# A change to a kernel

A Trainium2 kernel in Tile. Each change is traced through the code before it is run; then its result is given, and at the end why.

## The inputs

From the reference program:

~~~python
kernel_name = 'mk_decoder_postln_d4_seqx_r4_3a42c5'
~~~

The reference program's inputs, by name, type and shape:

~~~text
x: float32 [2, 1024, 256]
ctx_768: float32 [2, 154, 192]
mask_BxS2_bk0: bool [2, 154]
L0_attn_keys: float32 [4, 512, 256]
L0_attn_values: float32 [4, 512, 256]
L0_attn_attn_mask: bool [4, 512]
L0_attn_mu_r: float32 [256]
L0_attn_mu_k: float32 [256]
L0_attn_mu_v: float32 [256]
L0_attn_mu_g: float32 [256]
L0_attn_mu_a: float32 [256]
L0_attn_mu_d: float32 [256]
L0_attn_dA: float32 [256, 64]
L0_attn_dB: float32 [64, 256]
L0_attn_db: float32 [256]
L0_attn_aA: float32 [256, 64]
L0_attn_aB: float32 [64, 256]
L0_attn_ab: float32 [256]
L0_attn_gA: float32 [256, 64]
L0_attn_gB: float32 [64, 256]
L0_attn_rW1: float32 [256, 307]
L0_attn_rb1: float32 [307]
L0_attn_rW2: float32 [307, 256]
L0_attn_rb2: float32 [256]
L0_attn_kW1: float32 [256, 307]
L0_attn_kb1: float32 [307]
L0_attn_kW2: float32 [307, 256]
L0_attn_kb2: float32 [256]
L0_attn_vW1: float32 [256, 307]
L0_attn_vb1: float32 [307]
L0_attn_vW2: float32 [307, 256]
L0_attn_vb2: float32 [256]
L0_attn_oW1: float32 [256, 307]
L0_attn_ob1: float32 [307]
L0_attn_oW2: float32 [307, 256]
L0_attn_ob2: float32 [256]
L0_attn_rem_mult: float32 [256]
L0_attn_iclr_mix: float32 [256]
L0_attn_bonus_mult: float32 [256]
L0_attn_ln_g: float32 [256]
L0_attn_ln_b: float32 [256]
L0_xattn_wq: float32 [256, 256]
L0_xattn_bq: float32 [256]
L0_xattn_wk: float32 [192, 256]
L0_xattn_bk: float32 [256]
L0_xattn_wv: float32 [192, 256]
L0_xattn_bv: float32 [256]
L0_xattn_wo: float32 [256, 256]
L0_xattn_bo: float32 [256]
L0_ffn_rms_weight: float32 [256]
L0_ffn_gate_w: float32 [8, 256]
L0_ffn_w1: float32 [8, 896, 256]
L0_ffn_w2: float32 [8, 256, 896]
L0_ffn_w3: float32 [8, 896, 256]
L1_attn_Wq: float32 [256, 256]
L1_attn_Wkv: float32 [256, 512]
L1_attn_q_g: float32 [16]
L1_attn_q_b: float32 [16]
L1_attn_k_g: float32 [16]
L1_attn_k_b: float32 [16]
L1_attn_Wwin: float32 [256, 32]
L1_attn_bwin: float32 [32]
L1_attn_Wout: float32 [256, 256]
L1_xattn_Wq: float32 [256, 256]
L1_xattn_bq: float32 [256]
L1_xattn_Wk: float32 [192, 256]
L1_xattn_bk: float32 [256]
L1_xattn_Wv: float32 [192, 256]
L1_xattn_bv: float32 [256]
L1_xattn_Wo: float32 [256, 256]
L1_xattn_bo: float32 [256]
L1_ffn_w1: float32 [1024, 256]
L1_ffn_b1: float32 [1024]
L1_ffn_w2: float32 [256, 1024]
L1_ffn_b2: float32 [256]
L2_attn_q_w: float32 [256, 256]
L2_attn_kv_w: float32 [32, 256]
L2_attn_proj_w: float32 [256, 256]
L2_attn_proj_b: float32 [256]
L2_xattn_Wq: float32 [256, 256]
L2_xattn_bq: float32 [256]
L2_xattn_Wk: float32 [192, 256]
L2_xattn_bk: float32 [256]
L2_xattn_Wv: float32 [192, 256]
L2_xattn_bv: float32 [256]
L2_ffn_rW1: float32 [256, 1024]
L2_ffn_rb1: float32 [1024]
L2_ffn_rW2: float32 [1024, 1024]
L2_ffn_rb2: float32 [1024]
L2_ffn_rW3: float32 [1024, 8]
L2_ffn_rb3: float32 [8]
L2_ffn_eW1: float32 [8, 256, 1024]
L2_ffn_eb1: float32 [8, 1024]
L2_ffn_eW2: float32 [8, 1024, 256]
L2_ffn_eb2: float32 [8, 256]
L3_attn_Wq: float32 [256, 256]
L3_attn_Wkv: float32 [128, 256]
L3_attn_Wproj: float32 [256, 256]
L3_xattn_ln_x_g: float32 [192]
L3_xattn_ln_x_b: float32 [192]
L3_xattn_ln_l_g: float32 [256]
L3_xattn_ln_l_b: float32 [256]
L3_xattn_qn_g: float32 [64]
L3_xattn_kn_g: float32 [64]
L3_xattn_Wq: float32 [256, 256]
L3_xattn_Wkv: float32 [512, 192]
L3_xattn_Wlkv: float32 [512, 256]
L3_xattn_Wo: float32 [256, 256]
L3_xattn_bo: float32 [256]
L3_ffn_W1: float32 [1024, 256]
L3_ffn_b1: float32 [1024]
L3_ffn_W2: float32 [256, 1024]
L3_ffn_b2: float32 [256]
~~~

## The kernel

This version passes the check below. Parts that the changes do not touch are left out, as marked.

~~~python
from contextlib import ExitStack
import numpy as np
import concourse.bass as bass
import concourse.tile as tile
from concourse import mybir
from concourse._compat import with_exitstack
F = mybir.dt.float32
BF = mybir.dt.bfloat16
U8 = mybir.dt.uint8
I32 = mybir.dt.int32
AF = mybir.ActivationFunctionType
ALU = mybir.AluOpType
AX = mybir.AxisListType
B, S, D = 2, 1024, 256
T = B * S
NT = T // 128
TPB = S // 128
SK, DC = 154, 192
KH = SK // 2
H, HD = 16, 16
NCH = -(-H * SK // 128)
E0 = 307
NE = 8
CAP = 160
CH = CAP // 2
# ... lines 26 to 57 left out
ROWS, NROW = _offsets(_rows(), lambda n: n)
# ... lines 59 to 62 left out
def _constants():
# ... lines 64 to 74 left out
    parts = {
# ... lines 76 to 137 left out
class Decoder:
    def __init__(self, ctx, tc, ins, out):
        self.tc, self.nc, self.ins, self.out = tc, tc.nc, ins, out
# ... lines 141 to 160 left out
        self.ident = self.k("ident")
        self.ones_row = self.k("ones")[0:1, :]
        self.flip = 0
    def k(self, name):
        w = dict(_CONST)[name]
        return self.cst[:, CST[name]:CST[name] + w]
# ... lines 167 to 169 left out
    def pa(self):
        return self.psa.tile([128, 512], F, name="pa")
    def pt(self):
        return self.pst.tile([128, 512], F, name="pt")
    def po(self):
        return self.pso.tile([128, 512], F, name="po")
    def copy(self, dst, src):
        self.flip ^= 1
        if self.flip:
            self.nc.scalar.copy(dst, src)
        else:
            self.nc.vector.tensor_copy(dst, src)
    def mm(self, out, pairs):
        n = len(pairs)
        for i, (l, r) in enumerate(pairs):
            self.nc.tensor.matmul(out, l, r, start=(i == 0), stop=(i == n - 1))
    def row_pair(self, row, m=128):
        return (self.ones_row[:, :m], row)
# ... lines 188 to 215 left out
        ps = self.pt()
# ... lines 217 to 235 left out
    def residual(self, i, ps):
        self.nc.vector.tensor_tensor(self.x[:, i], self.x[:, i], ps, ALU.add)
        self.stats(i)
    def stats(self, i):
        self.nc.vector.bn_stats(self.st[:, i], self.x[:, i])
        self.nc.vector.bn_aggr(self.mv[:, i], self.st[:, i])
# ... lines 242 to 279 left out
    def l0_attn(self, w, after_loads):
        nc, tc = self.nc, self.tc
        self.make_xT()
        with ExitStack() as cx:
            dram = cx.enter_context(tc.tile_pool(name="l0dram", bufs=1, space=bass.MemoryType.DRAM))
            scr = {}
            with tc.tile_pool(name="l0a", bufs=2) as p:
# ... lines 287 to 358 left out
        nc.scalar.activation(by_chunk(dec), cum, AF.Exp, scale=LD)
        nc.scalar.activation(by_chunk(inv), cum, AF.Exp, scale=-LD)
        nc.scalar.activation(sg, sg, AF.Exp, scale=LD)
# ... lines 362 to 385 left out
    def l0_scan(self, w, scr, cx):
# ... lines 387 to 395 left out
        for s in range(TPB):
# ... lines 397 to 411 left out
            for j in range(4):
                u, a = divmod(j, 2)
                A, AB = slice(64 * a, 64 * a + C), slice(64 * a, 64 * a + 64)
                for g in chains:
                    b, c = g
                    X = S4[g][:, j]
# ... lines 418 to 430 left out
                    add = p.tile([128, 128], F, name="add", bufs=4)
# ... lines 432 to 456 left out
        xm = p.tile([128, 2, B, 128], F, name="xg", bufs=1)
# ... lines 458 to 475 left out
        gate = p.tile([128, 2, B, 128], F, name="xg", bufs=1)
# ... lines 477 to 499 left out
    def masked_heads(self, dst, src, n):
        sh = [128, 8, n]
        self.nc.gpsimd.tensor_tensor(dst, src.unsqueeze(1).to_broadcast(sh),
                                     self.k("hmask").unsqueeze(2).to_broadcast(sh), ALU.mult)
    def xattn(self, w, after_loads, layer, clip):
# ... lines 505 to 507 left out
        with ExitStack() as cx:
            dram = cx.enter_context(tc.tile_pool(name="xadram", bufs=1, space=bass.MemoryType.DRAM))
            p1 = cx.enter_context(tc.tile_pool(name="xa1", bufs=1))
# ... lines 511 to 519 left out
            for i in range(NT):
# ... lines 521 to 538 left out
                flat = e.rearrange("p h k -> p (h k)")
# ... lines 540 to 569 left out
        ps = self.po()
        self.mm(ps[:, :D], [(oT[:, c], wo[:, c]) for c in range(2)] + ([self.row_pair(bo)] if bo is not None else []))
        self.residual(i, ps[:, :D])
    def top2(self, p, lg):
        nc = self.nc
        sh = [128, NT, NE]
        bc = lambda a: a.unsqueeze(2).to_broadcast(sh)
        desc = self.k("desc").unsqueeze(1).to_broadcast(sh)
# ... lines 578 to 598 left out
        m1, h1, m2, h2 = res
        return m1, m2, h1, h2
    def weigh(self, p, m1, m2, h1, h2):
        nc = self.nc
        sh = [128, NT, NE]
        cw = p.tile(sh, F, name="cw")
        t = p.tile(sh, F, name="t2t")
        nc.vector.tensor_tensor(cw, h1, m1.unsqueeze(2).to_broadcast(sh), ALU.mult)
        nc.vector.tensor_tensor(t, h2, m2.unsqueeze(2).to_broadcast(sh), ALU.mult)
        nc.vector.tensor_tensor(cw, cw, t, ALU.add)
        return cw
# ... lines 610 to 612 left out
    IF = 896
    def load_l0_ffn(self):
        s = self.slot()
        return {"gate": self.load(s, self.ins["L0f_gate"])}
    def l0_ffn(self, w, after_loads):
        nc, tc = self.nc, self.tc
        NB, NC = self.NB, self.IF // 128
        with ExitStack() as cx:
            dram = cx.enter_context(tc.tile_pool(name="f0dram", bufs=1, space=bass.MemoryType.DRAM))
            p1 = cx.enter_context(tc.tile_pool(name="f01", bufs=1))
            p = cx.enter_context(tc.tile_pool(name="f0", bufs=3))
            hd = dram.tile([T, D], F, name="hd")
            yd = dram.tile([2 * T + 128, D], F, name="yd")
# ... lines 626 to 630 left out
            for i in range(NT):
# ... lines 632 to 637 left out
                pl = self.po()
                self.mm(pl[:, :NE], [(self.xt(c, i), w["gate"][:, c]) for c in range(2)])
                self.copy(lg[:, i], pl[:, :NE])
                nc.gpsimd.tensor_tensor(self.x[:, i], self.x[:, i], self.x[:, i], ALU.add)
            m1, m2, h1, h2 = self.top2(p1, lg)
            with tc.tile_pool(name="f0b", bufs=1) as pb:
                widx, gidx, sidx = self.l0_blocks(pb, h1, h2)
                idx = p1.tile([128, 3, NB], I32, name="idx")
                for a, s in enumerate((widx, gidx, sidx)):
                    nc.vector.tensor_copy(idx[:, a], s)
            tot = p1.tile([128, NT], F, name="mtot")
            nc.vector.tensor_tensor(tot, m1, m2, ALU.add)
            nc.vector.reciprocal(tot, tot)
            nc.vector.tensor_tensor(m1, m1, tot, ALU.mult)
            nc.vector.tensor_tensor(m2, m2, tot, ALU.mult)
            after_loads()
            at = lambda a, j: bass.IndirectOffsetOnAxis(ap=idx[:, a, j:j + 1], axis=0)
            with tc.tile_pool(name="f0w", bufs=4) as pw:
                ready, hids = {}, {}
                def fetch(j):
                    wt = pw.tile([128, SLOT], F, name="ew")
                    nc.gpsimd.indirect_dma_start(wt, None, self.ins["L0f_w"], at(0, j))
                    xg = pw.tile([128, D], F, name="xg")
                    nc.gpsimd.indirect_dma_start(xg, None, hd[:, :], at(1, j))
                    ready[j] = wt, xg
# ... lines 663 to 668 left out
                def up(j):
                    wt, _, xgT = ready[j]
                    half = self.IF * 2
                    hid = p.tile([128, NC, 128], F, name="hid")
                    for m0, m1_ in ((0, 4), (4, NC)):
                        pa, pg = self.pa(), self.pa()
                        n = (m1_ - m0) * 128
                        for m in range(m0, m1_):
                            o = (m - m0) * 128
# ... lines 678 to 683 left out
                        nc.vector.tensor_tensor(hid[:, m0:m1_].rearrange("p m t -> p (m t)"), a[:, :n], pg[:, :n], ALU.mult)
                    hids[j] = hid
                def down(j):
                    wt, hid = ready.pop(j)[0], hids.pop(j)
                    w2 = wt[:, 4 * self.IF:].rearrange("p (m d) -> p m d", d=D)
                    ps = self.po()
                    self.mm(ps[:, :D], [(hid[:, m], w2[:, m]) for m in range(NC)])
                    y = p.tile([128, D], F, name="y")
                    nc.scalar.copy(y, ps[:, :D])
                    nc.gpsimd.indirect_dma_start(yd[:, :], at(2, j), y, None)
                for j in range(3):
                    fetch(j)
                turn(0)
                for j in range(NB + 1):
                    if j + 3 < NB:
                        fetch(j + 3)
                    if j < NB:
                        up(j)
                        if j + 1 < NB:
# ... lines 703 to 722 stand in the diff
        w["bwin"] = self.rows(s, "L1_attn_bwin", 32)
        w["gain"] = self.rows_all(s, "L1_attn_q_g", 32)
        w["bias"] = self.rows_all(s, "L1_attn_q_b", 32)
        return w
    def l1_attn(self, w, after_loads):
        nc, tc = self.nc, self.tc
        after_loads()
        self.make_xT()
        W = 17
        PADS = S + W - 1
        with ExitStack() as cx:
            dram = cx.enter_context(tc.tile_pool(name="w1dram", bufs=1, space=bass.MemoryType.DRAM))
            p1 = cx.enter_context(tc.tile_pool(name="w1a", bufs=1))
            kd = [dram.tile([PADS, D], F, name=f"kd{b}") for b in range(B)]
            vd = [dram.tile([PADS, D], F, name=f"vd{b}") for b in range(B)]
            q = p1.tile([128, NT, D], F, name="q")
            pen = p1.tile([128, NT, W, H], F, name="pen")
            with tc.tile_pool(name="w1b", bufs=2) as p, tc.tile_pool(name="w1c", bufs=1) as pb:
                zero = pb.tile([8, D], F, name="zero")
                nc.vector.memset(zero, 0.0)
                for b in range(B):
                    for t in (kd[b], vd[b]):
                        nc.sync.dma_start(t[0:8], zero)
                        nc.sync.dma_start(t[8 + S:16 + S], zero)
                kk = pb.tile([128, NT, D], F, name="kk")
                mean = pb.tile([128, NT, 2, H], F, name="mean")
                var = pb.tile([128, NT, 2, H], F, name="var")
                wp = pb.tile([128, NT, 2, H], F, name="wp")
                heads = lambda a: a.rearrange("p (h d) -> p h d", h=H)
                for i in range(NT):
                    b, r = divmod(i, TPB)
                    for n, dst, cols in (("Wq", q[:, i], 0), ("Wkv", kk[:, i], 0), ("Wkv", None, D), ("Wwin", None, 0)):
                        ps = self.pa()
                        if n == "Wwin":
                            self.mm(ps[:, :32], [(self.xt(c, i), w[n][:, c]) for c in range(2)] + [self.row_pair(w["bwin"])])
# ... lines 758 to 766 left out
                    for a, src in enumerate((q[:, i], kk[:, i])):
                        nc.vector.tensor_reduce(mean[:, i, a], heads(src), AX.X, ALU.add)
                        nc.vector.tensor_scalar(mean[:, i, a], mean[:, i, a], 1.0 / HD, None, ALU.mult)
                        nc.vector.tensor_tensor(heads(src), heads(src),
                                                mean[:, i, a].unsqueeze(2).to_broadcast([128, H, HD]), ALU.subtract)
                        sq = p.tile([128, D], F, name="sq")
                        nc.gpsimd.tensor_tensor(sq, src, src, ALU.mult)
                        nc.vector.tensor_reduce(var[:, i, a], heads(sq), AX.X, ALU.add)
                nc.scalar.activation(var, var, AF.Sqrt, scale=1.0 / HD, bias=self.eps5)
# ... lines 776 to 779 left out
                sh = [128, W, H]
                for i in range(NT):
                    for a, src in enumerate((q[:, i], kk[:, i])):
                        s3 = heads(src)
                        s3h = [128, H, HD]
                        nc.vector.tensor_tensor(s3, s3, var[:, i, a].unsqueeze(2).to_broadcast(s3h), ALU.mult)
                        for t, op in (("gain", ALU.mult), ("bias", ALU.add)):
                            nc.gpsimd.tensor_tensor(s3, s3, w[t][:, a * HD:(a + 1) * HD].unsqueeze(1).to_broadcast(s3h), op)
                    b, r = divmod(i, TPB)
                    nc.sync.dma_start(kd[b][8 + r * 128:136 + r * 128], kk[:, i])
                    nc.vector.tensor_tensor(pen[:, i], wp[:, i, 0].unsqueeze(1).to_broadcast(sh),
                                            self.k("rel").unsqueeze(2).to_broadcast(sh), ALU.subtract)
                    nc.gpsimd.tensor_tensor(pen[:, i], pen[:, i], wp[:, i, 1].unsqueeze(1).to_broadcast(sh), ALU.mult)
                    nc.scalar.activation(pen[:, i], pen[:, i], AF.Sigmoid, scale=-1.0)
            with tc.tile_pool(name="w1d", bufs=2) as p:
                sh = [128, W, H]
                for i in range(NT):
                    b, r = divmod(i, TPB)
                    win = {}
                    for n, t in (("k", kd[b]), ("v", vd[b])):
                        win[n] = p.tile([128, W, H, HD], F, name="win_" + n, bufs=2 if n == "k" else 1)
                        src = bass.AP(tensor=t.tensor, offset=t.offset + r * 128 * D, ap=[[D, 128], [1, W * D]])
                        nc.sync.dma_start(win[n].rearrange("p w h d -> p (w h d)"), src)
                    k3 = win["k"].rearrange("p w h d -> p w (h d)")
                    nc.vector.tensor_tensor(k3, k3, q[:, i].unsqueeze(1).to_broadcast([128, W, D]), ALU.mult)
                    s = p.tile([128, W, H], F, name="s")
                    nc.vector.tensor_reduce(s, win["k"], AX.X, ALU.add)
# ... lines 807 to 811 left out
                    nc.vector.tensor_reduce(mx, by_head, AX.X, ALU.max)
# ... lines 813 to 833 left out
        nc.vector.tensor_reduce(r, w, AX.X, ALU.add, apply_absolute_value=True)
        ps = self.po()
# ... lines 836 to 861 left out
    def l1_ffn(self, w, after_loads):
# ... lines 863 to 865 left out
        with ExitStack() as cx:
            p1 = cx.enter_context(tc.tile_pool(name="b1p", bufs=1))
# ... lines 868 to 878 left out
            for g in range(4):
# ... lines 880 to 901 left out
                for k in range(4):
# ... lines 903 to 907 left out
                    for m in range(2):
                        pt = self.pt()
# ... lines 910 to 913 left out
                    nc.gpsimd.tensor_tensor(self.x[:, i], self.x[:, i], w["b2"], ALU.add)
# ... lines 915 to 923 left out
    def l2_attn(self, w, after_loads):
# ... lines 925 to 927 left out
        W = 64
        with ExitStack() as cx:
            p1 = cx.enter_context(tc.tile_pool(name="la1", bufs=1))
# ... lines 931 to 938 left out
            for a in range(2):
                rows = slice(a * W, (a + 1) * W)
                self.copy(v[rows, :, a, 0:HD], ps[rows].rearrange("p (k d) -> p k d", d=HD))
                nc.gpsimd.memset(v[rows, :, a, HD:HD + 1], 1.0)
            kT = p1.tile([128, T], F, name="kT")
            for t0 in range(0, T, 512):
                ps = self.pa()
                self.mm(ps, [(w["k"][:, c], self.xT[:, c, t0:t0 + 512]) for c in range(2)])
                self.copy(kT[:, t0:t0 + 512], ps)
            qT = p1.tile([128, 2, T], F, name="qT")
            self.features(qT, w["q"], None, None)
            for i in range(NT):
# ... lines 951 to 953 left out
                for c in range(2):
# ... lines 955 to 960 left out
                    nc.vector.tensor_reduce(mx, s3, AX.X, ALU.max)
                    e = p.tile([128, 8, W], F, name="e")
                    nc.vector.tensor_tensor(e, s3, mx.unsqueeze(2).to_broadcast([128, 8, W]), ALU.subtract)
                    nc.scalar.activation(e, e, AF.Exp, scale=0.25)
                    pt = self.pt()
                    for h in range(4):
                        nc.tensor.transpose(pt[:, h * 128:(h + 1) * 128], e[:, 2 * h:2 * h + 2], self.ident)
                    self.copy(eT[:, c * 4:c * 4 + 4], pt.rearrange("p (h t) -> p h t", h=4))
                av = self.po()
# ... lines 970 to 974 left out
    def load_l2_xattn(self):
        s = self.slot()
        w = {m: self.load(s, self.ins[f"L2x_w{m}"], 128 if m == "q" else 96) for m in "qkv"}
        w["bv"] = self.rows(s, "L2_xattn_bv", D)
        return w
    def l2_xattn(self, w, after_loads):
# ... lines 981 to 983 left out
        with ExitStack() as cx:
            p1 = cx.enter_context(tc.tile_pool(name="lx1", bufs=1))
            p = cx.enter_context(tc.tile_pool(name="lx", bufs=2))
# ... lines 987 to 989 left out
            for b in range(B):
                for c in range(2):
                    ps = self.pa()
                    o = b * SK + c * KH
                    self.mm(ps[:KH, :D], [(self.ctxT[:, k, o:o + KH], w["v"][:96, k]) for k in range(2)]
                            + [self.row_pair(w["bv"], KH)])
                    self.copy(v[:, b, c], ps[:KH, :D])
            qT = p1.tile([128, 2, T], F, name="qT")
            self.features(qT, w["q"], AF.Identity, "L2_xattn_bq")
            for i in range(NT):
                b = i // TPB
# ... lines 1001 to 1004 left out
                nc.vector.tensor_reduce(mx, ps[:, :SK], AX.X, ALU.max)
                nc.vector.tensor_scalar(mx, mx, -1.0 / 16.0, None, ALU.mult)
                e = p.tile([128, SK], F, name="e")
                nc.scalar.activation(e, ps[:, :SK], AF.Exp, bias=mx, scale=1.0 / 16.0, accum_out=rs)
                nc.vector.reciprocal(rs, rs)
                pt = self.pt()
                for k in range(2):
                    nc.tensor.transpose(pt[:KH, k * 128:(k + 1) * 128], e[:, k * KH:(k + 1) * KH], self.ident)
                eT = p.tile([KH, 2, 128], F, name="eT")
                self.copy(eT, pt[:KH, 0:256].rearrange("p (k t) -> p k t", k=2))
                av = self.po()
                self.mm(av[:, :D], [(eT[:, k], v[:, b, k]) for k in range(2)])
                nc.vector.scalar_tensor_tensor(self.x[:, i], av[:, :D], rs, self.x[:, i], ALU.mult, ALU.add)
                self.stats(i)
    def load_l2_ffn(self):
        i = self.ins
        s = self.slot()
        w = {"rW1": self.load(s, i["L2f_rW1"]), "rW3": self.load(s, i["L2f_rW3"])}
        a = self.load(s, i["L2f_rW2"][:384])
        w["rb3"] = self.rows(s, "L2_ffn_rb3", NE)
        s = self.slot()
        b = self.load(s, i["L2f_rW2"][384:])
        w["rW2"] = [a[:, k] for k in range(3)] + [b[:, k] for k in range(5)]
        return w
    def load_expert2(self, e):
# ... lines 1030 to 1044 stand in the diff
                    cols = slice(g * 512, (g + 1) * 512)
                    ha = p.tile([128, MC, 512], F, name="ha")
                    hb = p.tile([128, MC, 512], F, name="hb")
                    for m in range(MC):
                        ps = self.pa()
                        self.mm(ps, [(w["rW1"][:, c, m * 128:(m + 1) * 128], self.xT[:, c, cols]) for c in range(2)])
                        nc.scalar.activation(ha[:, m], ps, AF.Relu, bias=self.col("L2_ffn_rb1", m))
                    for m in range(MC):
                        ps = self.pa()
                        self.mm(ps, [(w["rW2"][k][:, m * 128:(m + 1) * 128], ha[:, k]) for k in range(MC)])
                        nc.scalar.activation(hb[:, m], ps, AF.Relu, bias=self.col("L2_ffn_rb2", m))
                    for k in range(4):
                        ps = self.po()
                        self.mm(ps[:, :NE], [(hb[:, m, k * 128:(k + 1) * 128], w["rW3"][:, m]) for m in range(MC)]
                                + [self.row_pair(w["rb3"])])
# ... lines 1060 to 1132 stand in the diff
    def l3_attn(self, w, after_loads):
        nc, tc = self.nc, self.tc
        after_loads()
        self.make_xT()
        NH = 20
        with ExitStack() as cx:
            p1 = cx.enter_context(tc.tile_pool(name="r1", bufs=1))
            p = cx.enter_context(tc.tile_pool(name="r2", bufs=2))
            qT = p1.tile([128, 2, T], F, name="qT")
            kT = p1.tile([128, 2, T], F, name="kT")
            v = p1.tile([128, NT, 4, HD + 1], F, name="v")
            nc.gpsimd.memset(v, 1.0)
            table = lambda n, r: self.k(n)[:, r * HD:(r + 1) * HD].unsqueeze(1)
            for i in range(NT):
                r = i % TPB
# ... lines 1148 to 1151 left out
                nc.scalar.copy(qk.rearrange("p h d -> p (h d)"), ps[:, :NH * HD])
                nc.scalar.copy(v[:, i, :, 0:HD], ps[:, NH * HD:NH * HD + 64].rearrange("p (h d) -> p h d", h=4))
# ... lines 1154 to 1156 left out
                nc.vector.tensor_reduce(n, t, AX.X, ALU.add)
# ... lines 1158 to 1161 left out
                nc.vector.tensor_tensor(qk, qk, n.unsqueeze(2).to_broadcast([128, NH, HD]), ALU.mult)
# ... lines 1163 to 1168 left out
                nc.gpsimd.tensor_copy(kr, qk[:, 16:20].unsqueeze(2).to_broadcast([128, 4, 4, HD]))
                cols = slice(i * 128, (i + 1) * 128)
                self.copy(qT[:, :, cols], self.transpose_pair(qk[:, 0:16].rearrange("p h d -> p (h d)")))
                self.copy(kT[:, :, cols], self.transpose_pair(kr.rearrange("p a b d -> p (a b d)")))
            old = None
            for i in range(NT):
                r = i % TPB
# ... lines 1176 to 1178 left out
                av = self.po()
                src = [(kx, i, "own")] + ([(old, i - 1, "prev")] if r else [])
                for h0 in range(0, H, 4):
                    es = []
                    for t, j, m in src:
# ... lines 1184 to 1188 left out
                        nc.scalar.activation(e.rearrange("p h t -> p (h t)"), ps, AF.Exp, scale=0.25)
                        nc.vector.tensor_tensor(e, e, self.k(m).unsqueeze(1).to_broadcast([128, 4, 128]), ALU.mult)
                        es.append((e, j))
# ... lines 1192 to 1195 left out
    def load_l3_xattn(self):
        s = self.slot()
        w = {m: self.load(s, self.ins[f"L3x_{m}"], 96 if m == "Wkv" else 128) for m in ("Wq", "Wkv", "Wlkv", "Wo")}
        w["bo"] = self.rows(s, "L3_xattn_bo", D)
        return w
    def rms_heads(self, p, ps, rows):
# ... lines 1202 to 1206 left out
        nc.vector.tensor_reduce(n[:rows], o[:rows], AX.X, ALU.add)
# ... lines 1208 to 1210 left out
        nc.vector.tensor_tensor(o[:rows], t, n[:rows].unsqueeze(2).to_broadcast([rows, 4, 64]), ALU.mult)
        return o.rearrange("p h d -> p (h d)")
    def l3_xattn(self, w, after_loads):
# ... lines 1214 to 1218 left out
        with ExitStack() as cx:
            p1 = cx.enter_context(tc.tile_pool(name="x1", bufs=1))
            p = cx.enter_context(tc.tile_pool(name="x2", bufs=2))
# ... lines 1222 to 1235 left out
            for n in range(4):
                nc.vector.tensor_scalar(ctx[:, n], ctx[:, n], mv[:, n, 0:1], rs[:, n:n + 1], ALU.subtract, ALU.mult)
                pt = self.pt()
# ... lines 1239 to 1264 left out
            for b in range(B):
# ... lines 1266 to 1269 left out
                for n in range(10):
                    if n < 2:
                        rows, k0 = KH, n * KH
                        o = b * SK + k0
                        pairs = [(cT[:, c, o:o + KH], w["Wkv"][:96, c]) for c in range(2)]
                    else:
                        rows, k0 = 128, SK + (n - 2) * 128
                        pairs = [(self.xt(c, b * TPB + n - 2), w["Wlkv"][:, c]) for c in range(2)]
                    ps = self.pa()
                    self.mm(ps[:rows], pairs)
                    nc.scalar.copy(v[:rows, n], ps[:rows, D:2 * D])
                    kn = self.rms_heads(p, ps[:rows, :D], rows)
                    pt = self.pt()
                    for c in range(2):
                        nc.tensor.transpose(pt[:, c * 128:c * 128 + rows], kn[:rows, c * 128:(c + 1) * 128], self.ident[:rows, :rows])
                    k3 = pt[:, 0:256].rearrange("p (c t) -> p c t", c=2)[:, :, :rows]
# ... lines 1286 to 1291 left out
                for r in range(TPB):
                    self.l3_xattn_tile(p, b * TPB + r, b, qT, kT, kc, v, mrow, w)
        self.psum(4, 2, 2)
    def load_l3_ffn(self):
        s = self.slot()
        w = {m: self.load(s, self.ins[f"L3f_{m}"]) for m in ("W1", "W2")}
        w["raw1"] = s[0][:, 0:2048]
        w["raw2"] = s[0][:, 2048:4096]
        w["b2"] = self.rows(s, "L3_ffn_b2", D)
        return w
    def l3_ffn(self, w, after_loads):
# ... lines 1303 to 1305 left out
        with tc.tile_pool(name="t1", bufs=2) as p:
            self.ternary(p, w["raw1"], w["raw1"], 1024 * D, True)
            self.ternary(p, w["raw2"], w["raw2"], 1024 * D, True)
            for g in range(4):
# ... lines 1310 to 1314 left out
                for k in range(4):
                    ps = self.po()
                    self.mm(ps[:, :D], [(h[:, m, k * 128:(k + 1) * 128], w["W2"][:, m]) for m in range(8)] + [self.row_pair(w["b2"])])
                    self.residual(g * 4 + k, ps[:, :D])
    NB = 2 * NT + NE - 1
    def floor128(self, p, dst, src):
        nc = self.nc
        nc.vector.tensor_scalar(dst, src, 1.0 / 128.0, 0.498046875, ALU.mult, ALU.subtract)
        nc.vector.tensor_scalar(dst, dst, ROUND, None, ALU.add)
        nc.vector.tensor_scalar(dst, dst, -ROUND, None, ALU.add)
    def running_count(self, p, cnt, groups):
        nc = self.nc
        flat = lambda a: a.rearrange("p n e -> p (n e)")
        sh = [128, NT, NE]
        tot, place, before = p.tile(sh, F, name="tot"), p.tile(sh, F, name="place"), p.tile(sh, F, name="before")
        ps = self.pa()
        nc.tensor.matmul(ps[:, :NT * NE], self.k("ones"), flat(cnt), start=True, stop=True)
        pq = self.pa()
        nc.tensor.matmul(pq[:, :NT * NE], self.k("strict"), flat(cnt), start=True, stop=True)
        nc.vector.tensor_copy(flat(tot), ps[:, :NT * NE])
        n = NT // groups
        for b in range(groups):
            nc.vector.memset(before[:, b * n], 0.0)
            for r in range(1, n):
                i = b * n + r
                nc.vector.tensor_tensor(before[:, i], before[:, i - 1], tot[:, i - 1], ALU.add)
        nc.vector.tensor_tensor(flat(place), flat(before), pq[:, :NT * NE], ALU.add)
        return place, before, tot
    def l0_blocks(self, p, h1, h2):
        nc = self.nc
        NB, sh = self.NB, [128, NT, NE]
        cnt = p.tile(sh, F, name="cnt")
        nc.vector.tensor_tensor(cnt, h1, h2, ALU.add)
        place, before, tot = self.running_count(p, cnt, 1)
        n, nb, end = (p.tile([128, NE], F, name=a) for a in ("n", "nb", "end"))
        nc.vector.tensor_tensor(n, before[:, NT - 1], tot[:, NT - 1], ALU.add)
        nc.vector.tensor_scalar(n, n, 127.0, None, ALU.add)
        self.floor128(p, nb, n)
        nc.vector.tensor_copy(end[:, 0:1], nb[:, 0:1])
        for e in range(1, NE):
            nc.vector.tensor_tensor(end[:, e:e + 1], end[:, e - 1:e], nb[:, e:e + 1], ALU.add)
        blk = self.k("blk")
        full = p.tile([128, NB, NE], F, name="full")
        eb = p.tile([128, NB], F, name="eb")
        widx = p.tile([128, NB], I32, name="widx")
        s3 = [128, NB, NE]
        nc.vector.tensor_tensor(full, end.unsqueeze(1).to_broadcast(s3), blk.unsqueeze(2).to_broadcast(s3), ALU.is_le)
        nc.vector.tensor_reduce(eb, full, AX.X, ALU.add)
        nc.vector.tensor_scalar(eb, eb, float(NE - 1), 128.0, ALU.min, ALU.mult)
        nc.vector.tensor_scalar(widx, eb, self.k("tok")[:, 0:1], None, ALU.add)
# ... lines 1365 to 1384 stand in the diff
        G = 8
        for g in range(N2 // G):
            hot_r = p.tile([128, G, 128], F, name="hot_r", bufs=2)
            s5 = [128, G, 128]
            nc.vector.tensor_tensor(hot_r, self.k("slots")[:, 0:128].unsqueeze(1).to_broadcast(s5),
                                    two(pr)[:, g * G:(g + 1) * G].to_broadcast(s5), ALU.is_equal)
            for j in range(G):
                i = g * G + j
                nc.tensor.matmul(ps[:, :NB], hot_r[:, j], hot_b[:, i], start=(i == 0), stop=(i == N2 - 1))
        row, t = p.tile([128, NB], F, name="row"), p.tile([128, NB], F, name="rowt")
        sidx, gidx = p.tile([128, NB], I32, name="sidx"), p.tile([128, NB], I32, name="gidx")
        nc.vector.tensor_scalar(row, ps[:, :NB], self.k("tok")[:, 0:1], 2.0 * T, ALU.add, ALU.add)
        nc.vector.tensor_scalar(row, row, ROUND, None, ALU.add)
        nc.vector.tensor_scalar(row, row, -ROUND, None, ALU.add)
        nc.vector.tensor_copy(sidx, row)
        for lim in (2.0, 1.0):
# ... lines 1401 to 1407 stand in the diff
        PS = bass.MemoryType.PSUM
        self.psa, self.pst, self.pso = [cx.enter_context(self.tc.tile_pool(name=n, bufs=b, space=PS))
                                        for n, b in (("psa", a), ("pst", t), ("pso", o))]
    def psum_close(self):
        if self.psum_cx is not None:
            self.psum_cx.close()
        self.psum_cx = None
    def l3_xattn_tile(self, p, i, b, qT, kT, kc, v, mrow, w):
        nc = self.nc
        HW, NK = 64, SK + S
        tok = slice(i * 128, (i + 1) * 128)
        half = [slice(0, HW), slice(HW, 128)]
        oT = p.tile([128, 2, 128], F, name="oT")
        for c in range(2):
# ... lines 1422 to 1429 left out
            self.mm(pc3, [(qT[:, c, tok], kc[:, c]), self.row_pair(mrow[:, b])])
            m6 = p.tile([128, 2, 3], F, name="m6")
            mx = p.tile([128, 2], F, name="mx")
            for n in range(2):
                for a in range(2):
                    nc.vector.tensor_reduce(m6[:, a, n:n + 1], wide[a, n], AX.X, ALU.max)
            nc.vector.tensor_reduce(m6[:, :, 2], pc3, AX.X, ALU.max)
            nc.vector.tensor_reduce(mx, m6, AX.X, ALU.max, negate=True)
# ... lines 1438 to 1446 left out
            nc.vector.tensor_reduce(rs, s6, AX.X, ALU.add)
            nc.vector.reciprocal(rs, rs)
            ri = p.tile([128, 2, HW], F, name="ri")
            nc.gpsimd.tensor_copy(ri, rs.unsqueeze(2).to_broadcast([128, 2, HW]))
            eT = p.tile([128, 20, 128], F, name="eT")
            at = {}
            jobs = [(n, a) for n in range(2) for a in range(2)] + [(n, a) for a in range(2) for n in range(2, 10)]
            for g in range(5):
                pt = self.pt()
                rows = KH if g == 0 else 128
                for s, (n, a) in enumerate(jobs[g * 4:g * 4 + 4]):
                    k0 = n * KH if n < 2 else SK + (n - 2) * 128
                    nc.tensor.transpose(pt[:rows, s * 128:(s + 1) * 128], e[:, a, k0:k0 + rows], self.ident)
                    at[n, a] = eT[:rows, g * 4 + s]
                self.copy(eT[:rows, g * 4:g * 4 + 4], pt[:rows].rearrange("p (n t) -> p n t", n=4))
            av = self.po()
            for n in range(10):
                rows = KH if n < 2 else 128
                for a in range(2):
                    o = (2 * c + a) * HW
                    nc.tensor.matmul(av[half[a], 0:128], v[:rows, n, o:o + HW], at[n, a], start=(n == 0), stop=(n == 9))
            pr = self.pt()
            nc.tensor.transpose(pr[:, 0:128], ri.rearrange("p a d -> p (a d)"), self.ident)
            rT = p.tile([128, 128], F, name="rT")
            nc.scalar.copy(rT, pr[:, 0:128])
            nc.vector.tensor_tensor(oT[:, c], av[:, 0:128], rT, ALU.mult)
        ps = self.po()
        self.mm(ps[:, :D], [(oT[:, c], w["Wo"][:, c]) for c in range(2)] + [self.row_pair(w["bo"])])
        self.residual(i, ps[:, :D])
    def xattn_chunks(self):
        res = []
        for k in range(NCH):
            r = min(128, H * SK - k * 128)
            h0, h1 = k * 128 // SK, (k * 128 + r - 1) // SK
            res.append((h0, h1 - h0 + 1, r))
        return res
    def xattn_keys(self, w, layer, p1, p, dram):
# ... lines 1484 to 1489 left out
        for b in range(B):
            vd = dram.tile([NCH * 128, HD], F, name=f"vd{b}")
# ... lines 1492 to 1514 left out
    def l0_pairs(self, p, scr, dram, b, half, nv, bt, rk):
# ... lines 1516 to 1518 left out
        for c in range(2):
            for tt in range(4):
# ... lines 1521 to 1531 left out
                pt = self.pt()
                for i, src in enumerate((nv, rk)):
                    for u in range(2):
                        n = 4 * tt + 2 * u
                        o = i * 256 + u * 128
                        nc.tensor.transpose(pt[:, o:o + 128], src[:, c, n:n + 2].rearrange("p n a t -> p (n a t)"), self.ident)
                lgs = p.tile([128, 2, 8, C], F, name="lgs")
                nc.vector.tensor_tensor(lgs.rearrange("p u h t -> p (u h) t"), lg.rearrange("p (n t) -> p n t", t=C),
                                        self.k("later").unsqueeze(1).to_broadcast([128, 16, C]), ALU.mult)
# ... lines 1541 to 1544 left out
                nc.scalar.copy(pk, pt)
                gp = self.po()
# ... lines 1547 to 1552 left out
                for a in range(2):
                    A = slice(64 * a, 64 * a + C)
                    nc.scalar.copy(pk[A, 256:512], gp[A, 0:256])
                t = scr["pk", b, half * 4 + tt, c] = dram.tile([128, 512], F, name=f"pk{b}{half}{tt}{c}")
                nc.sync.dma_start(t, pk)
        self.l0_invert(p, scr, dram, b, half, ld)
    def l0_invert(self, p, scr, dram, b, half, ld):
        nc = self.nc
        C = self.CK
        flat = ld.rearrange("c t u a s x -> (c t u a) s x")
        li = p.tile([128, C, 2, C], F, name="li", bufs=1)
        mi = p.tile([128, C, 2, C], F, name="mi", bufs=1)
        for q in range(4):
            nc.sync.dma_start(li[32 * q:32 * q + 32].rearrange("p s h t -> p s (h t)"), flat[:, :, q * 64:(q + 1) * 64])
# ... lines 1567 to 1570 left out
        for s in range(C - 1):
            n = C - 1 - s
            sh = [128, s + 1, 2, n]
            pr = p.tile([128, 512], F, name="pr")
            prod = pr[:, 0:(s + 1) * 2 * n].rearrange("p (c h t) -> p c h t", c=s + 1, h=2)
            nc.vector.tensor_tensor(prod, li[:, s, :, s + 1:].unsqueeze(1).to_broadcast(sh),
                                    mi[:, 0:s + 1, :, s].unsqueeze(3).to_broadcast(sh), ALU.mult)
            dst = mi[:, 0:s + 1, :, s + 1:]
            nc.vector.tensor_tensor(dst, dst, prod, ALU.subtract)
        md = scr["md", b, half] = dram.tile([2, 4, 2, 2, C, 256], F, name=f"md{b}{half}")
        flat = md.rearrange("c t u a s x -> (c t u a) s x")
        for q in range(4):
            nc.sync.dma_start(flat[:, :, q * 64:(q + 1) * 64], mi[32 * q:32 * q + 32].rearrange("p s h t -> p s (h t)"))
    def l0_read(self, p, b, y, fm, pk, S4):
        nc = self.nc
        C = self.CK
        out = self.po()
        pd = self.pt()
        for i, n in enumerate(("d", "bonus")):
            for c in range(2):
                o = i * 256 + c * 128
                nc.tensor.transpose(pd[:, o:o + 128], fm[n][:, b, c], self.ident)
        db = p.tile([128, 512], F, name="db")
        nc.scalar.copy(db, pd)
        for c in range(2):
# ... lines 1596 to 1599 left out
            pt = self.pt()
            for u in range(2):
                nc.tensor.transpose(pt[:, u * 128:(u + 1) * 128], pk[g][:, 256 + u * 128:384 + u * 128], self.ident)
            tk = p.tile([128, 256], F, name="tk")
            nc.scalar.copy(tk, pt[:, 0:256])
            ps = self.pt()
            for j in range(4):
                nc.tensor.transpose(ps[:, j * 128:(j + 1) * 128], S4[g][:, j], self.ident)
            st = p.tile([128, 4, 128], F, name="st")
            nc.scalar.copy(st.rearrange("p j n -> p (j n)"), ps)
# ... lines 1610 to 1613 left out
                    nc.tensor.matmul(qy[64 * a:64 * a + 64, u * 256:(u + 1) * 256], tk[:, j * 64:(j + 1) * 64],
                                     rx[:, :, j * C:(j + 1) * C], start=True, stop=True)
            qs = p.tile([128, 2, 8, C], F, name="qs")
            nc.vector.tensor_tensor(qs.rearrange("p u h t -> p (u h) t"), qy.rearrange("p (n t) -> p n t", t=C),
                                    self.k("upto").unsqueeze(1).to_broadcast([128, 16, C]), ALU.mult)
            for j in range(4):
                u, a = divmod(j, 2)
                R, AB = slice(j * C, (j + 1) * C), slice(64 * a, 64 * a + 64)
                nc.tensor.matmul(out[R, c * 128:(c + 1) * 128], r[:, j * C:(j + 1) * C], st[:, j], start=True, stop=False)
                for h in range(8):
                    o = h * HD
                    nc.tensor.matmul(out[R, c * 128 + o:c * 128 + o + HD], qs[AB, u, h], pk[g][AB, u * 128 + o:u * 128 + o + HD],
# ... lines 1626 to 1631 stand in the diff
        loads = [getattr(self, "load_" + n) for n in self.LAYERS]
        w = loads[0]()
        for i, name in enumerate(self.LAYERS):
            nxt = []
            def after_loads(i=i, nxt=nxt):
                if i + 1 < len(loads):
                    nxt.append(loads[i + 1]())
            getattr(self, name)(w, after_loads)
            self.post_norm()
            w = nxt[0] if nxt else None
        for i in range(NT):
            self.nc.sync.dma_start(self.out[i * 128:(i + 1) * 128], self.x[:, i])
        self.psum_close()
@with_exitstack
def tile_decoder(ctx: ExitStack, tc: tile.TileContext, ins: dict, out: bass.AP):
    ctx.enter_context(tc.nc.allow_non_contiguous_dma(reason="strided feature-major scratch"))
    Decoder(ctx, tc, ins, out).run()
def kernel(**inputs):
# ... lines 1650 to 1652 left out
    arrays, ins = {}, {}
    for name, a in _layout(inputs).items():
        arrays[f"in_{name}_dram"] = a
        ins[name] = nc.dram_tensor(f"in_{name}_dram", a.shape, mybir.dt.from_np(a.dtype), kind="ExternalInput").ap()
    out = nc.dram_tensor("out_0_dram", (T, D), F, kind="ExternalOutput").ap()
    with tile.TileContext(nc) as tc:
        tile_decoder(tc, ins, out)
    r = run_bass_kernel_spmd(nc, [arrays], core_ids=[0])
    return r.results[0]["out_0_dram"].reshape(B, S, D)
~~~

## The check

Each version is built for the chip and then run in the instruction-level simulator with its race detector on. The run must end, and the outputs must be finite and agree with the reference within bounds. A version can fail by a data race, a semaphore race, a deadlock, NaN or inf, wrong values, a read of memory that it has not written, or a refusal by the build. The simulator fills memory that was never written with NaN and refuses most reads of bytes that still belong to an earlier tile. Tile gives a tile its slot at its first write; tiles of one tag take their slots in the order in which the code first writes them, while other ready work may be reordered; a deadlock over slots is found when the kernel is built. The race detector takes semaphore waits and drains, with what follows from them, as order. Queue order serves between TensorE's matmuls and transposes, except in the row-tile case below; on another engine it does not order a compute instruction's write after an earlier compute instruction's read, whatever the distance. It also counts as data races, when nothing orders them, two engines on one PSUM bank and 32-partition quadrant, reads included; two matmuls from different row tiles of one tiling mode into one bank and quadrant; and two Pool instructions in which different Q7 cores both read or both write the same 16 partitions, the cores being counted from each operand's start partition. A wait on an engine's compute instruction covers its earlier compute instructions. Most reads of SBUF or PSUM bytes last written under another tensor's name are refused, padding included.

## Change 1, to the kernel above

~~~diff
--- before.py
+++ after.py
@@ -703,20 +703,7 @@
                             turn(j + 1)
                     if j:
                         down(j - 1)
-            with tc.tile_pool(name="f0y", bufs=2) as py:
-                for g in range(NT // 4):
-                    ys = []
-                    for c in range(2):
-                        y = py.tile([128, 4, D], F, name=f"y{c}")
-                        o = c * T + g * 512
-                        nc.sync.dma_start(y, yd[o:o + 512].rearrange("(n p) d -> p n d", p=128))
-                        ys.append(y)
-                    for k in range(4):
-                        i = g * 4 + k
-                        nc.scalar.activation(ys[1][:, k], ys[1][:, k], AF.Copy, scale=m2[:, i:i + 1])
-                        nc.gpsimd.tensor_tensor(self.x[:, i], self.x[:, i], ys[1][:, k], ALU.add)
-                        nc.vector.scalar_tensor_tensor(self.x[:, i], ys[0][:, k], m1[:, i:i + 1], self.x[:, i], ALU.mult, ALU.add)
-                        self.stats(i)
+            self.add_pairs(yd, m1, m2)
     def load_l1_attn(self):
         s = self.slot()
         w = {m: self.load(s, self.ins[f"L1a_{m}"]) for m in ("Wq", "Wkv", "Wwin", "Wout")}
@@ -1030,15 +1017,21 @@
         s = self.slot()
         w = [self.load(s, self.ins[f"L2f_{m}"][e]) for m in ("eW1", "eW2")]
         t, o = s
-        self.nc.sync.dma_start(t[0:1, o:o + D], self.ins["rows"][:, ROWS["L2_ffn_eb2"] + e * D:ROWS["L2_ffn_eb2"] + (e + 1) * D])
-        return w + [t[0:1, o:o + D]]
+        r = ROWS["L2_ffn_eb2"] + e * D
+        self.nc.sync.dma_start(t[:, o:o + D], self.ins["rows"][0:1, r:r + D].to_broadcast([128, D]))
+        return w + [t[:, o:o + D]]
     def l2_ffn(self, w, after_loads):
         nc, tc = self.nc, self.tc
         self.make_xT()
         HID, MC = 1024, 8
         sh = [128, NT, NE]
         with ExitStack() as cx:
+            dram = cx.enter_context(tc.tile_pool(name="m0", bufs=1, space=bass.MemoryType.DRAM))
             p1 = cx.enter_context(tc.tile_pool(name="m1", bufs=1))
+            xd = dram.tile([T, D], F, name="xd")
+            yd = dram.tile([2 * T + 128, D], F, name="yd2")
+            for g in range(4):
+                nc.sync.dma_start(xd[512 * g:512 * (g + 1)].rearrange("(n p) d -> p n d", p=128), self.x[:, 4 * g:4 * g + 4])
             lg = p1.tile(sh, F, name="lg")
             with tc.tile_pool(name="m2", bufs=1) as p:
                 for g in range(4):
@@ -1060,73 +1053,49 @@
                         nc.vector.tensor_copy(lg[:, g * 4 + k], ps[:, :NE])
             ex = self.load_expert2(0)
             m1, m2, h1, h2 = self.top2(p1, lg)
-            cw = self.weigh(p1, m1, m2, h1, h2)
-            cnt = p1.tile(sh, F, name="cnt")
-            nc.vector.tensor_tensor(cnt, h1, h2, ALU.add)
-            flat = lambda a: a.rearrange("p n e -> p (n e)")
-            tot = p1.tile(sh, F, name="tot")
-            place = p1.tile(sh, F, name="place")
-            ps = self.pa()
-            nc.tensor.matmul(ps[:, :NT * NE], self.k("ones"), flat(cnt), start=True, stop=True)
-            nc.vector.tensor_copy(flat(tot), ps[:, :NT * NE])
-            before = p1.tile(sh, F, name="before")
-            for b in range(B):
-                nc.vector.memset(before[:, b * TPB], 0.0)
-                for r in range(1, TPB):
-                    i = b * TPB + r
-                    nc.vector.tensor_tensor(before[:, i], before[:, i - 1], tot[:, i - 1], ALU.add)
-            ps = self.pa()
-            nc.tensor.matmul(ps[:, :NT * NE], self.k("strict"), flat(cnt), start=True, stop=True)
-            nc.vector.tensor_tensor(flat(place), flat(before), ps[:, :NT * NE], ALU.add)
-            nc.vector.tensor_scalar(cnt, cnt, -4096.0, 4096.0, ALU.mult, ALU.add)
-            nc.vector.tensor_tensor(place, place, cnt, ALU.add)
-            s4 = [128, NE, CAP]
-            slots = self.k("slots").unsqueeze(1).to_broadcast(s4)
-            xd = p1.tile([128, NE, 2, B, CAP], F, name="xd")
+            idx = p1.tile([128, 2, 3 * NE], I32, name="idx")
             with tc.tile_pool(name="m3", bufs=1) as p:
-                for b in range(B):
-                    hot = p.tile([128, TPB, NE, CAP], F, name="hot")
-                    for r in range(TPB):
-                        nc.vector.tensor_tensor(hot[:, r], slots, place[:, b * TPB + r].unsqueeze(2).to_broadcast(s4), ALU.is_equal)
-                    for c in range(2):
-                        for e0, n in ((0, 3), (3, 3), (6, 2)):
-                            ps = self.pa()
-                            p3 = ps[:, :n * CAP].rearrange("p (e s) -> p e s", e=n)
-                            self.mm(p3, [(self.x[:, b * TPB + r, c * 128:(c + 1) * 128], hot[:, r, e0:e0 + n]) for r in range(TPB)])
-                            self.copy(xd[:, e0:e0 + n, c, b], p3)
+                for a, s in enumerate(self.l2_places(p, m1, m2, h1, h2)):
+                    nc.vector.tensor_copy(idx[:, a], s)
             p = cx.enter_context(tc.tile_pool(name="m4", bufs=2))
-            eo = p1.tile([CH, NE, B * 2, D], F, name="eo")
             NS = B * CAP
+            parts = ((0, 128), (128, 128), (256, NS - 256))
+            at = lambda a, j, n: bass.IndirectOffsetOnAxis(ap=idx[:n, a, j:j + 1], axis=0)
+            def fetch(e):
+                got = []
+                for k, (_, n) in enumerate(parts):
+                    xg = p.tile([128, D], F, name=f"xg{k}")
+                    nc.gpsimd.indirect_dma_start(xg[:n], None, xd[:, :], at(0, 3 * e + k, n))
+                    got.append(xg)
+                return got
+            got = fetch(0)
             for e in range(NE):
                 w1, w2, b2 = ex
                 if e + 1 < NE:
                     ex = self.load_expert2(e + 1)
                 else:
                     after_loads()
+                xe = p.tile([128, 2, NS], F, name="xe")
+                for k, (o, n) in enumerate(parts):
+                    pt = self.pt()
+                    for c in range(2):
+                        nc.tensor.transpose(pt[:, c * 128:c * 128 + n], got[k][:n, c * 128:(c + 1) * 128], self.ident[:n, :n])
+                    self.copy(xe[:, :, o:o + n], pt[:, 0:256].rearrange("p (c t) -> p c t", c=2)[:, :, 0:n])
+                if e + 1 < NE:
+                    got = fetch(e + 1)
                 h = p.tile([128, MC, NS], F, name="h")
                 for m in range(MC):
                     ps = self.pa()
-                    self.mm(ps[:, :NS], [(w1[:, c, m * 128:(m + 1) * 128], xd[:, e, c].rearrange("p b s -> p (b s)")) for c in range(2)])
+                    self.mm(ps[:, :NS], [(w1[:, c, m * 128:(m + 1) * 128], xe[:, c]) for c in range(2)])
                     nc.scalar.activation(h[:, m], ps[:, :NS], AF.Relu, bias=self.col("L2_ffn_eb1", e * MC + m))
-                for k in range(B * 2):
+                for k, (o, n) in enumerate(parts):
                     ps = self.po()
-                    self.mm(ps[:CH, :D], [(h[:, m, k * CH:(k + 1) * CH], w2[:, m]) for m in range(MC)] + [self.row_pair(b2, CH)])
-                    self.copy(eo[:, e, k], ps[:CH, :D])
-            for i in range(NT):
-                b = i // TPB
-                hot = p.tile([128, NE, CAP], F, name="hotw")
-                nc.vector.tensor_tensor(hot, slots, place[:, i].unsqueeze(2).to_broadcast(s4), ALU.is_equal)
-                nc.gpsimd.tensor_tensor(hot, hot, cw[:, i].unsqueeze(2).to_broadcast(s4), ALU.mult)
-                hotT = p.tile([CH, NE * 2, 128], F, name="hotT")
-                for g in range(4):
-                    pt = self.pt()
-                    for k in range(4):
-                        e, a = divmod(g * 4 + k, 2)
-                        nc.tensor.transpose(pt[:CH, k * 128:(k + 1) * 128], hot[:, e, a * CH:(a + 1) * CH], self.ident)
-                    self.copy(hotT[:, g * 4:g * 4 + 4], pt[:CH].rearrange("p (k t) -> p k t", k=4))
-                ps = self.po()
-                self.mm(ps[:, :D], [(hotT[:, e * 2 + a], eo[:, e, b * 2 + a]) for e in range(NE) for a in range(2)])
-                self.residual(i, ps[:, :D])
+                    self.mm(ps[:n, :D], [(h[:, m, o:o + n], w2[:, m]) for m in range(MC)])
+                    y = p.tile([128, D], F, name="y", bufs=3)
+                    nc.vector.tensor_tensor(y[:n], ps[:n, :D], b2[:n], ALU.add)
+                    out = bass.IndirectOffsetOnAxis(ap=idx[:n, 1, 3 * e + k:3 * e + k + 1], axis=0)
+                    nc.gpsimd.indirect_dma_start(yd[:, :], out, y[:n], None)
+            self.add_pairs(yd, m1, m2)
     def load_l3_attn(self):
         s = self.slot()
         return {m: self.load(s, self.ins[f"L3a_{m}"]) for m in ("Wq", "Wkv", "Wproj")}
@@ -1365,20 +1334,25 @@
         nc.vector.tensor_tensor(n, end, nb, ALU.subtract)
         nc.vector.tensor_scalar(n, n, 128.0, None, ALU.mult)
         nc.vector.tensor_tensor(place, place, n.unsqueeze(1).to_broadcast(sh), ALU.add)
-        pos, pb, pr, val = (p.tile([128, 2, NT], F, name=a) for a in ("pos", "pb", "pr", "val"))
+        pos, pb, pr = (p.tile([128, 2, NT], F, name=a) for a in ("pos", "pb", "pr"))
         for c, h in enumerate((h1, h2)):
             nc.vector.tensor_tensor(cnt, h, place, ALU.mult)
             nc.vector.tensor_reduce(pos[:, c], cnt, AX.X, ALU.add)
         self.floor128(p, pb, pos)
         nc.vector.scalar_tensor_tensor(pr, pb, -128.0, pos, ALU.mult, ALU.add)
+        gidx, sidx = self.pair_rows(p, pb, pr, NB)
+        return widx, gidx, sidx
+    def pair_rows(self, p, pb, pr, NB):
+        nc = self.nc
+        val = p.tile([128, 2, NT], F, name="val")
         for c in range(2):
             nc.vector.tensor_tensor(val[:, c], self.k("tok"), pr[:, c], ALU.subtract)
-        nc.vector.tensor_scalar(val[:, 0], val[:, 0], -2.0 * T, None, ALU.add)
-        nc.vector.tensor_scalar(val[:, 1], val[:, 1], -1.0 * T, None, ALU.add)
+            nc.vector.tensor_scalar(val[:, c], val[:, c], (c - 2.0) * T, None, ALU.add)
         N2 = 2 * NT
         hot_b = p.tile([128, N2, NB], F, name="hot_b")
         s4 = [128, N2, NB]
         two = lambda a: a.rearrange("p c n -> p (c n)").unsqueeze(2)
+        blk = self.k("blk")[:, 0:NB]
         nc.vector.tensor_tensor(hot_b, blk.unsqueeze(1).to_broadcast(s4), two(pb).to_broadcast(s4), ALU.is_equal)
         nc.vector.tensor_tensor(hot_b, hot_b, two(val).to_broadcast(s4), ALU.mult)
         ps = self.po()
@@ -1401,7 +1375,23 @@
             nc.vector.tensor_scalar(t, row, lim * T, -1.0 * T, ALU.is_ge, ALU.mult)
             nc.vector.tensor_tensor(row, row, t, ALU.add)
         nc.vector.tensor_copy(gidx, row)
-        return widx, gidx, sidx
+        return gidx, sidx
+    def add_pairs(self, yd, m1, m2):
+        nc = self.nc
+        with self.tc.tile_pool(name="pairs", bufs=2) as py:
+            for g in range(NT // 4):
+                ys = []
+                for c in range(2):
+                    y = py.tile([128, 4, D], F, name=f"y{c}")
+                    o = c * T + g * 512
+                    nc.sync.dma_start(y, yd[o:o + 512].rearrange("(n p) d -> p n d", p=128))
+                    ys.append(y)
+                for k in range(4):
+                    i = g * 4 + k
+                    nc.scalar.activation(ys[1][:, k], ys[1][:, k], AF.Copy, scale=m2[:, i:i + 1])
+                    nc.gpsimd.tensor_tensor(self.x[:, i], self.x[:, i], ys[1][:, k], ALU.add)
+                    nc.vector.scalar_tensor_tensor(self.x[:, i], ys[0][:, k], m1[:, i:i + 1], self.x[:, i], ALU.mult, ALU.add)
+                    self.stats(i)
     def psum(self, a, t, o):
         self.psum_close()
         cx = self.psum_cx = ExitStack()
@@ -1626,6 +1616,30 @@
                                      start=False, stop=(h == 7))
         nc.vector.tensor_tensor(y[:, b], out[:, 0:256], db[:, 0:256], ALU.mult)
         nc.gpsimd.tensor_tensor(y[:, b], y[:, b], db[:, 256:512], ALU.add)
+    def l2_places(self, p, m1, m2, h1, h2):
+        nc = self.nc
+        cnt = p.tile([128, NT, NE], F, name="cnt")
+        nc.vector.tensor_tensor(cnt, h1, h2, ALU.add)
+        place, _, _ = self.running_count(p, cnt, B)
+        rank, ex, pb, pr = (p.tile([128, 2, NT], F, name=a) for a in ("rank", "ex", "pb", "pr"))
+        desc = self.k("desc").unsqueeze(1).to_broadcast([128, NT, NE])
+        for c, (h, m) in enumerate(((h1, m1), (h2, m2))):
+            nc.vector.tensor_tensor(cnt, h, place, ALU.mult)
+            nc.vector.tensor_reduce(rank[:, c], cnt, AX.X, ALU.add)
+            nc.vector.tensor_tensor(cnt, h, desc, ALU.mult)
+            nc.vector.tensor_reduce(ex[:, c], cnt, AX.X, ALU.add)
+        drop = p.tile([128, 2, NT], F, name="drop")
+        nc.vector.tensor_scalar(drop, rank, float(CAP), None, ALU.is_ge)
+        for c, m in enumerate((m1, m2)):
+            nc.vector.tensor_tensor(pr[:, c], m, drop[:, c], ALU.mult)
+            nc.vector.tensor_tensor(m, m, pr[:, c], ALU.subtract)
+        nc.vector.tensor_scalar(rank[:, :, TPB:], rank[:, :, TPB:], float(CAP), None, ALU.add)
+        self.floor128(p, pb, rank)
+        nc.vector.scalar_tensor_tensor(pr, pb, -128.0, rank, ALU.mult, ALU.add)
+        nc.vector.scalar_tensor_tensor(pb, ex, -3.0, pb, ALU.mult, ALU.add)
+        nc.vector.tensor_scalar(pb, pb, 3.0 * NE, None, ALU.add)
+        nc.vector.scalar_tensor_tensor(pb, drop, -4096.0, pb, ALU.mult, ALU.add)
+        return self.pair_rows(p, pb, pr, 3 * NE)
     LAYERS = ("l0_attn", "l0_xattn", "l0_ffn", "l1_attn", "l1_xattn", "l1_ffn",
               "l2_attn", "l2_xattn", "l2_ffn", "l3_attn", "l3_xattn", "l3_ffn")
     def run(self):
~~~

### Trace

1. The hunks in order.
 - `l0_ffn`: the tail loop moves into `self.add_pairs(yd, m1, m2)`; the pool is now "pairs" (tags y0, y1, bufs=2).
 - `load_expert2`: the bias `b2` becomes `t[:, o:o + D]`, broadcast to 128 partitions.
 - `l2_ffn` head: DRAM pool "m0" with xd [2048,256] and yd (named yd2) [4224,256]; four stores of `self.x` into xd.
 - `l2_ffn` body: cw, one-hot dispatch, eo and hotT go. New are idx [128,2,24] I32, gathers xg0..xg2, transposes through `pt` into xe [128,2,320], scatter of y into yd, then `add_pairs`.
 - `l0_blocks`: its last part becomes `pair_rows(p, pb, pr, NB)`.
 - `add_pairs`: new method, the moved text.
 - `l2_places`: new method; ranks, drop mask, block numbers, then `pair_rows` with 24 blocks.

2. `l0_ffn`. The moved loop has the same operands and order. It runs within the same ExitStack, so the DRAM tile yd is still alive. In layer 0 the block count is `NB = 2 * NT + NE - 1` = 39, room for every one of the 4096 pairs after rounding, so each row of yd[0:4096] is scattered to. Nothing changes there.

3. `pair_rows` arithmetic. The old code added -2T to c=0 and -T to c=1; the new line adds `(c - 2.0) * T`, that is -4096 and -2048. Equal. `val` is allocated inside from the same pool p. `blk[:, 0:NB]` takes 39 columns for layer 0 and 24 for layer 2, inside the same constant. For a pair of token t, choice c, in slot s, the matmul gives t - s + (c-2)T, and adding s and 2T gives t + cT. For an empty slot the sum is 0, giving 4096 + s, a dump row below 4224. For gidx the two `lim` trips subtract T at most twice: 4096+s becomes s, a valid row. The indices are in bounds.

4. `load_expert2`. The old code already wrote D columns at `o`, on partition 0; the new one writes those columns on all 128. The source is row 0 broadcast, a repeated read, which the Trainium skill allows for a DMA source. The consumer `nc.vector.tensor_tensor(y[:n], ps[:n, :D], b2[:n], ALU.add)` has one PSUM and one SBUF input, both starting at partition 0. Legal on VectorE.

5. Gathers and transposes. parts are (0,128), (128,128), (256,64), for NS = 320. For k=2, n=64, `got[k][:64, ...]` is transposed with `ident[:64,:64]` into pt columns 0:64 and 128:192. The copy takes `[:, :, 0:n]`, so only those columns are read. xe columns 0:320 are all written over three trips. Does a slot of xg run out? Tags xg0..xg2 have two slots each; fetch(1) comes after the transposes of expert 0, and fetch(2) reuses the slots of expert 0 after those readers. No cycle in that order. Each `h` is read by three parts within its own iteration.

6. xd. The four DMAs write rows 512g..512g+511 from `self.x[:, 4g:4g+4]`, covering all 2048 rows. The gather names `xd[:, :]`, so Tile sees the dependency on those stores. The later change of self.x in `add_pairs` follows the stores as a tracked write after read. Gathered rows are always written rows.

7. Space. eo took 8·4·256·4 = 32 KiB, xd in SBUF 8·2·2·160·4 = 20 KiB, and hot in m3 8·8·160·4 = 40 KiB; all go. New: two xe (5 KiB), six xg (6 KiB), three y (3 KiB), hot_b 3 KiB, hot_r 8 KiB, pairs 16 KiB. The total falls.

8. `l2_places`. Ranks come from `running_count(p, cnt, B)`: with groups=2, `before` is reset at i=0 and i=8, so ranks are per batch and per expert. `drop` is rank >= 160. For a dropped pair the weight goes to `m - m*1`, which is 0. Batch 1's rank then gains 160, so kept ranks are 0..159 and 160..319, blocks 0, 1, 2, matching the parts. With a descending table (its left-out line is not visible, but `3.0 * NE` minus 3·desc fits 8-e) the block is 3e+floor. For a dropped pair `nc.vector.scalar_tensor_tensor(pb, drop, -4096.0, pb, ALU.mult, ALU.add)` makes pb at most about 30 - 4096, negative. `blk` then never equals it, so the pair appears in no slot, neither in gidx nor in sidx.

9. Which rows of yd are written? The only writer is `nc.gpsimd.indirect_dma_start(yd[:, :], out, y[:n], None)`, with row t + cT for a kept pair and a dump row 4096+s otherwise. A dropped pair's row t + cT gets no write; no memset or zero store to yd is in the hunk.

10. Does a drop happen? Per batch there are 1024 tokens with two choices, 2048 pairs. Capacity per batch is 8·160 = 1280. At least 768 pairs are dropped in each batch, whatever the router gives: 1536 or more rows of yd[0:4096] are never written under this tile. This holds on every schedule and input, as long as each token has two choices, which h1 and h2 give.

11. Who reads them? `add_pairs` loads `yd[o:o + 512]` for c=0,1 and g=0..3, that is all 4096 rows, into y0 and y1. Then `nc.scalar.activation(ys[1][:, k], ys[1][:, k], AF.Copy, scale=m2[:, i:i + 1])` multiplies by the weight, and `scalar_tensor_tensor(... m1 ..., ALU.mult, ALU.add)` does the same for c=0. Does the zero weight rescue it? With finite leftovers, yes; but never-written memory is filled with NaN, and 0·NaN is NaN. It enters self.x[:, i], then bn_stats and the norm, and reaches the output. The old code had no such read: a dropped pair had an all-zero one-hot column against a fully written eo.

12. The nature of the first failure. If the DRAM of yd2 is fresh, its fill gives NaN. The printed lines do not show how a DRAM pool is placed. The scatter names the whole of yd, so the build itself has a writer for the read and has no ground to object.

13. Remaining places. Scatters from different blocks may hit the same dump rows; each names `yd[:, :]`, so Tile orders them. Within one DMA the dump rows 4096+s differ by partition and kept rows are unique, as the Trainium skill's DMA page demands for an indirect scatter. In part 2 only 64 index rows are used, and kept pr there is 0..63.

14. Weighing. The indices, shapes, space and ordering hold. The certain fault is that at least 1536 rows of yd are read unwritten and then multiplied by zero weights, which does not cancel NaN. The forecast is NaN arising in `add_pairs` of layer 2; a refused read of unwritten bytes is the nearest alternative.

Verdict before the run: it produces NaN or inf (chance of passing: 4 in 100).

### Result

The version produced NaN or inf.

~~~text
NonfiniteError: yd2_19391 has 47616 nan elements, 36.328125%
~~~

## Trying a fix

Steps 9 to 11 found it: 47616 elements are 186 rows of 256, and 36.328125% makes the read 512 rows, one `add_pairs` load from the tile named yd2. Dropped pairs' rows were never written. The repair must put finite values there before the scatters.

~~~diff
--- before.py
+++ after.py
@@ -1031,4 +1031,8 @@
             xd = dram.tile([T, D], F, name="xd")
             yd = dram.tile([2 * T + 128, D], F, name="yd2")
+            zero = p1.tile([128, 4, D], F, name="zero")
+            nc.vector.memset(zero, 0.0)
+            for o in range(0, 2 * T, 512):
+                nc.sync.dma_start(yd[o:o + 512].rearrange("(n p) d -> p n d", p=128), zero)
             for g in range(4):
                 nc.sync.dma_start(xd[512 * g:512 * (g + 1)].rearrange("(n p) d -> p n d", p=128), self.x[:, 4 * g:4 * g + 4])
~~~

Eight stores of 512 rows zero all 4096 rows that `add_pairs` loads. Each scatter names `yd[:, :]`, so Tile makes it wait for the zeros, and a dropped pair then adds zero times zero. The tile `zero` costs 4 KiB per partition, against 52 KiB freed with eo and the old xd. What remains is a hidden value fault: the block numbers rest on the left-out `desc` table. A pass is likely. Chance of passing: 82 in 100.

The patched version passed the check.

The run confirms that zeros under the scatters end the fault, and it bears out the `desc` order that the forecast left as a guess; the patched version was not run on a chip. The patch cures: every row that `add_pairs` loads now has a writer. It gives up 4 KiB and makes the scatters wait for the zero stores, which also cover rows written again later. Layer 0 needs no such stores, since its 39 blocks hold every pair.

## Why change 1 failed

The rule that decides is the check's: never-written memory is NaN, and a zero weight does not cancel it. Before the change layer 2 combined through eo, which was fully written, so a dropped pair met only finite values.

On a chip the zero weight cancels finite leftovers but not NaN or inf bits, so harm is possible but not settled.

The trace in hindsight. The forecast was right, by the real cause. Steps 9 to 11 decided it: one writer, a bound of 768 dropped pairs per batch, and a load of every row. The bound of 1536 rows recounts as 2 × (2048 − 1280), which makes an average of at least 192 over the eight loads; one load with slightly fewer unwritten rows does not contradict it. Step 11's path on through `self.x` to the output did not run, since the report names yd2 itself. The result settles the doubt in step 12: the read gave NaN. Step 8 rested on the left-out order of `desc`, which the pass of the patched version bears out.

To carry over. When a dense combine is replaced by a scatter to a DRAM tile that is read back whole, count whether the scatter reaches every row that is read. A zero weight on the dropped rows does not stand in for a write, because zero times NaN is NaN.
